# A change to a kernel

A Trainium2 kernel in raw Bass. Each change is traced through the code before it is run; then its result is given, and at the end why.

## The inputs

The reference program's inputs, by name, type and shape:

~~~text
x: float32 [32, 256, 128]
adj: float32 [32, 256, 256]
L0_gnn_epsilon: float32 []
L0_gnn_W1: float32 [128, 512]
L0_gnn_b1: float32 [512]
L0_gnn_rms_weight: float32 [512]
L0_gnn_W2: float32 [512, 128]
L0_gnn_b2: float32 [128]
L0_ffn_W_gat: float32 [128, 16]
L0_ffn_att_src: float32 [4, 4]
L0_ffn_att_dst: float32 [4, 4]
L0_ffn_b_gat: float32 [16]
L0_ffn_ln_gamma: float32 [16]
L0_ffn_ln_beta: float32 [16]
L0_ffn_W1: float32 [4, 128, 256]
L0_ffn_b1: float32 [4, 256]
L0_ffn_W2: float32 [4, 256, 128]
L0_ffn_b2: float32 [4, 128]
L0_ffn_edge_index: int32 [2, 524288]
~~~

## The kernel

This version passes the check below. Parts that the changes do not touch are left out, as marked.

~~~python
from contextlib import ExitStack
import concourse.bass as bass
from concourse import mybir
P = 128
GRAPHS, NODES, D = 32, 256, 128
H = 512
M = GRAPHS * NODES
TILES = M // P
EXPERTS, HEADS, F = 4, 4, 256
HK = HEADS * EXPERTS
EDGES = 524288
ECOLS = EDGES // P
ETILES = ECOLS + TILES
ROW = 2 * HEADS + HK
OWN = M // P
SEG, KEEP1, REAL1, GROUP2, KEEP2, SENT = 128, 56, 24, 4, 56, 320
CELL = 16
BKEYS = P * CELL
SEG_B, KEEP_B1, GROUP_B2, KEEP_B2, OWNED = 128, 40, 4, 104, 384
CHUNKS = OWNED // P
BATCH = 16
K_REAL, K_FAR = 2048, 1 << 23
SEND = 10
PART = 80
FARCOLS = (ECOLS // SEG) * KEEP1
FB = 14
GATHER = 16
ACC = HEADS + HK
LN_EPS, RMS_EPS = 1e-5, 1e-6
LOW = -1e30
HC = H // P
FC = EXPERTS * F // P
GROUP, PAIR = 2 * P, 2
ARENA = 8 * OWNED * 2 + OWNED * ROW + 12 * OWNED
GROUPS = M // GROUP
KEPT = GROUPS // 4
EO = EXPERTS * D
BLOCK, SLOTS = 3, 4
BLOCKS = (GROUPS - KEPT) // BLOCK
def build(nc, x, adj, eps, W1, b1, rms_w, W2, b2, W_gat, att_src, att_dst, b_gat, ln_g, ln_b,
          We1, be1, We2, be2, edges, out):
    fp32, i32, bf16 = mybir.dt.float32, mybir.dt.int32, mybir.dt.bfloat16
    ALU, ACT, AX = mybir.AluOpType, mybir.ActivationFunctionType, mybir.AxisListType
    ctx = ExitStack()
    with ctx:
        def sb(name, shape, dt=fp32):
            return ctx.enter_context(nc.sbuf_tensor("sb_" + name, shape, dt))
        def pb(name, shape, dt=fp32):
            return ctx.enter_context(nc.psum_tensor("ps_" + name, shape, dt))
        def sem(name):
            return ctx.enter_context(nc.semaphore(name))
        table = nc.dram_tensor("table", [M + 1, ROW], fp32, kind="Internal").ap()
        state = nc.dram_tensor("state", [M + 1, ROW], fp32, kind="Internal").ap()
# ... lines 54 to 75 left out
        outputs = nc.dram_tensor("outputs", [(GROUPS - KEPT) * P, PAIR * EO], fp32, kind="Internal").ap()
        bkeys = nc.dram_tensor("bkeys", [P * BKEYS, 1], i32, kind="Internal").ap()
        arena = sb("arena", [P, ARENA])
        def region(at):
            def take(shape, dt=fp32):
                n = 1
                for k in shape:
                    n *= k
                words = n if dt in (fp32, i32) else (n + 1) // 2
                t = arena[:, take.at:take.at + words]
                take.at += words
                assert take.at <= ARENA, take.at
                t = t if dt == fp32 else t.bitcast(dt)
                letters = "abcd"[:len(shape)]
                if len(shape) > 1:
                    t = t.rearrange(f"p ({' '.join(letters)}) -> p {' '.join(letters)}",
                                    **{c: k for c, k in zip(letters[1:], shape[1:])})
                return t
            take.at = at
            return take
        src = x2nT[:, 0:ECOLS].bitcast(i32)
        dst = x2nT[:, ECOLS:2 * ECOLS].bitcast(i32)
        take = region(0)
        sent = take([SENT])
        where = take([SENT], i32)
        adjs = take([2, 2, NODES])
        shared = take.at
        work = take([3, ECOLS // 4])
        real1 = take([ECOLS // SEG, REAL1])
        lev2 = take([ECOLS // SEG // GROUP2, KEEP2])
        rank_w = take([5, SENT])
        keys_at = 8 * OWNED * 2 + OWNED + OWNED * ROW - ECOLS
        assert take.at <= keys_at
        keys = region(keys_at)([ECOLS // SEG, SEG])
        take = region(shared)
# ... lines 111 to 117 left out
        take = region(keys_at + ECOLS)
# ... lines 119 to 122 left out
        take = region(0)
        terms = take([8, OWNED])
        ow = take([2, HEADS, OWNED])
        assert 2 * CHUNKS * 16 * OWN <= take.at
        own = take([OWNED])
        rows = take([OWNED, ROW])
        assert take.at == keys_at + ECOLS
        idxT = take([OWNED], i32)
        dloT = take([OWNED], bf16)
        take.at += OWNED // 2
        parts_at = take.at
        bi = take([OWNED], i32)
        bw = take([8, OWNED])
        backT = ow.rearrange("p a h n -> p (a h) n")
        def parts_in(at):
            return region(at)([CHUNKS, BATCH, 3, ROW], bf16)
        part_words = CHUNKS * BATCH * 3 * ROW // 2
        parts = [parts_in(parts_at), parts_in(parts_at + part_words), parts_in(8 * OWNED)]
        hot_over_terms = region(0)([CHUNKS, OWN, BATCH], bf16)
        take = region(0)
# ... lines 143 to 145 left out
        take = region(0)
        srcs = take([ETILES], i32)
        dsts = take([ETILES], i32)
        take = region(0)
# ... lines 150 to 162 left out
        valid_n = sb("valid_n", [P, 4])
# ... lines 164 to 191 left out
        late = sb("late", [P, 2 * TILES * (ROW + HK)])
        agg = late[:, 0:TILES * ROW].rearrange("p (t c) -> p t c", c=ROW)
        odd = late[0:OWN, TILES * ROW:2 * TILES * ROW].rearrange("p (t c) -> p t c", c=ROW)
        gf = late[:, 2 * TILES * ROW:TILES * (2 * ROW + HK)].rearrange("p (t c) -> p t c", c=HK)
        gw = late[:, TILES * (2 * ROW + HK):].rearrange("p (t c) -> p t c", c=HK)
        lev1 = late[:, 0:FARCOLS].rearrange("p (g n) -> p g n", n=KEEP1)
        far_i = late[:, FARCOLS:2 * FARCOLS].bitcast(i32)
        half_block = P * FB // 2
        hot_lo = [late[:, k * half_block:(k + 1) * half_block].bitcast(bf16).rearrange("p (n c) -> p n c", c=FB) for k in range(2)]
        hot_hi = [late[:, (4 + k) * half_block // 2:(5 + k) * half_block // 2].bitcast(bf16).rearrange("p (n c) -> p n c", c=FB)
                  for k in range(2)]
        hot = [late[:, 2 * TILES * ROW:2 * TILES * ROW + CHUNKS * OWN * BATCH // 2].bitcast(bf16)
               .rearrange("p (c n b) -> p c n b", c=CHUNKS, b=BATCH), hot_over_terms]
# ... lines 205 to 223 left out
        ps_B = bank_O[:, 2 * D:2 * D + 2 * ROW]
        ps_F = bank_O[:, 0:TILES]
        ps_R, ps_X = bank_S[:, 0:NODES], bank_S[:, NODES:2 * NODES]
        halfH = [ps_H[:, k, 2 * j:2 * j + 2, :].rearrange("p a b -> p (a b)") for k in range(2) for j in range(2)]
        sums = [ps_H[:, :, :, :].rearrange("p a b n -> p (a b n)").rearrange("p (g w) -> p g w", g=4), ps_four[:, :, :]]
        banks = [bank_T[:, :], bank_A[:, :]] + halfH + [bank_O[:, :], bank_S[:, :]]
        names = ["src_loaded", "prep", "sorted_", "far_ready", "sent_ready", "bzero", "iotas", "hot_built", "hot_used",
                 "far_added", "merge_in", "merge_exp", "bk_loaded", "own_prep", "own_ready", "idx_in_psum", "idx_done", "far_taken", "dlo_done", "last_loaded",
                 "terms_in_psum", "terms_ready", "own_math", "exp_in", "exp_done", "back_ready", "back_in_psum", "backT_ready",
                 "vals_made", "hots_built", "hi_ready", "rem_ready", "mid_ready", "lo_ready", "agg_in_psum", "agg_out", "odd_moved", "agg_fin", "diff_ready", "total_in_psum",
                 "redo_ready", "staged_k", "staged_i", "rows_moved", "bk_clear", "xn_ready", "adjT_in_psum", "adjT_ready", "aggT_in_psum", "aggT_ready",
                 "h_in_psum", "sq_ready", "ss_in_psum", "u_ready", "s_ready", "o_in_psum", "x1_ready",
                 "x2n_ready", "x2nT_in_psum", "x2nT_ready", "tb_in_psum", "tb_ready", "weights", "ld_gat",
                 "const_a", "const_b", "gat_w", "wcat_ready", "state_init", "pool_const",
                 "edges_loaded", "edges_ready", "zero2_done",  "idx_ready", "dstf_ready", "eq_ready", "as_in_psum",
# ... lines 239 to 246 left out
        gathered = [sem(f"gathered{p}") for p in range(2)]
        tb_stored = [sem(f"tb_stored{p}") for p in range(2)]
        src_in, dst_in, state_in, row_stored = ([sem(f"{n}{p}") for p in range(2)]
                                                for n in ("src_in", "dst_in", "state_in", "row_stored"))
        out_stored = [sem(f"out_stored{p}") for p in range(2)]
        eo_stored = [sem(f"eo_stored{p}") for p in range(2)]
        eo_loaded = [sem(f"eo_loaded{k}") for k in range(SLOTS)]
        x_t = x.rearrange("g (u q) d -> g q u d", q=P)
        adj_t = adj.rearrange("g (u q) m -> g q u m", q=P)
        out_t = out.rearrange("g (u q) d -> g q u d", q=P)
        out_g = outputs.rearrange("(g p) c -> g p c", p=P)
        out_b = outputs.rearrange("(b g p) c -> b p g c", g=BLOCK, p=P)
        tab_t = table[0:M, :].rearrange("(g u q) c -> g q u c", u=2, q=P)
        FIRST, LOOP_FROM, LOOP_TO, END = -2, 6, GRAPHS - 2, GRAPHS + 5
        def piped(eng, step):
            for i in range(FIRST, LOOP_FROM):
                step(i, i % 2)
            with eng.Fori(LOOP_FROM // 2, LOOP_TO // 2) as j:
                step(2 * j, 0)
                step(2 * j + 1, 1)
            for i in range(LOOP_TO, END):
                step(i, i % 2)
        def on(i, lag):
            return not isinstance(i, int) or 0 <= i - lag < GRAPHS
        def some(eng, semaphore, value, most=GRAPHS):
            if not isinstance(value, int):
                eng.wait_ge(semaphore, value)
            elif value > 0:
                eng.wait_ge(semaphore, value if most is None else min(value, most))
        def alone(eng):
            eng.wait_ge(s["pool_const"], 2)
        def half(i, p):
            return (i - p) // 2 if isinstance(i, int) else (i - p) >> 1
        def batch_rows(k):
            return rows.rearrange("p (c n) v -> p c n v", c=CHUNKS)[:, :, k * BATCH:(k + 1) * BATCH, :]
        COMBINE_LINKS = 1 + (EXPERTS - 1) * BLOCK * PAIR
        def combine(eng, chain, done, n, gate, first, many, outputs_of):
            eng.tensor_copy(gate[:, 0:many, :], gates[:, bass.ds(first, many), :]).then_inc(s[chain], 1)
            eng.wait_ge(s[chain], n + 1)
            for e in range(EXPERTS):
                for u in range(many):
                    row = xs[:, bass.ds(first + u, 1), :].squeeze(1)
                    if e:
                        eng.wait_ge(s[chain], n + 2 + (e - 1) * many + u)
                    last = eng.scalar_tensor_tensor(row, outputs_of(u)[:, e * D:(e + 1) * D], gate[:, u, e:e + 1], row, ALU.mult, ALU.add)
                    if e < EXPERTS - 1:
                        last.then_inc(s[chain], 1)
            last.then_inc(s[done], 1)
        block = ctx.enter_context(nc.Block())
        @block.sync
        def _(sp):
            sp.dma_start(src, edges[0, :].rearrange("(p c) -> p c", p=P)).then_inc(s["src_loaded"], 16)
            sp.dma_start(dst, edges[1, :].rearrange("(p c) -> p c", p=P)).then_inc(s["src_loaded"], 16)
            n = 0
            for to, of in (
                (w1[:, :], W1), (b1_c[:, :], b1.rearrange("(c p) -> p c", p=P)),
                (rms_c[:, :], rms_w.rearrange("(c p) -> p c", p=P)),
                (w2[:, :, :], W2.rearrange("(c p) d -> p c d", p=P)),
                (b2_r[:, :], b2[None, :]),
# ... lines 306 to 322 left out
            for k in range(8):
                sp.dma_start(bkeys.rearrange("(p c) one -> p (c one)", p=P)[:, k * 256:(k + 1) * 256], bzeros[:, :]).then_inc(s["bzero"], 16)
            def step(i, p):
                q = 1 - p
                if on(i, -2):
                    some(sp, x_loaded[p], 16 * half(i + 2, p), None)
                    sp.dma_start(xs[:, bass.ds(2 * (i + 2), 2), :], x_t[bass.ds(i + 2, 1), :, :, :][0]).then_inc(x_loaded[p], 16)
                if on(i, -1):
                    some(sp, s["adjT_in_psum"], i)
                    sp.dma_start(adjs[:, q, :, :], adj_t[bass.ds(i + 1, 1), :, :, :][0]).then_inc(adj_loaded[q], 16)
                if on(i, 5):
                    sp.wait_ge(s["tb_ready"], i - 4)
                    sp.dma_start(tab_t[bass.ds(i - 5, 1), :, :, :][0], tb[:, q, :, :]).then_inc(tb_stored[q], 16)
# ... lines 336 to 341 left out
            with nc.allow_non_contiguous_dma(reason="four columns of the table"):
                sp.dma_start(a_dst[:, :, :], table[0:M, HEADS:2 * HEADS].rearrange("(t q) c -> q t c", q=P)).then_inc(s["last_loaded"], 16)
            sp.dma_start(last_node[:, :], table[M - 1:M, :].to_broadcast([P, ROW])).then_inc(s["last_loaded"], 16)
            def ostore(g, p):
                sp.wait_ge(s["eo_used"], PAIR * g + PAIR)
                sp.dma_start(out_g[bass.ds(g, 1), :, :][0], eo[:, p, :, :].rearrange("p k c -> p (k c)")).then_inc(eo_stored[p], 16)
# ... lines 348 to 354 left out
            with sp.If(again > 0):
                sp.wait_ge(s["zero2_done"], 1)
                sp.dma_start(srcs[:, 0:ECOLS], edges[0, :].rearrange("(p c) -> p c", p=P)).then_inc(s["edges_loaded"], 16)
                sp.dma_start(dsts[:, 0:ECOLS], edges[1, :].rearrange("(p c) -> p c", p=P)).then_inc(s["edges_loaded"], 16)
                sp.dma_start(table[M:M + 1, :], zrow[0:1, :]).then_inc(s["state_init"], 16)
                sp.dma_start(state[M:M + 1, :], st0[0:1, :]).then_inc(s["state_init"], 16)
# ... lines 361 to 366 left out
            def rstore(g, n, signal):
                sp.dma_start(out_t[bass.ds(g, n), :, :, :].rearrange("g q u d -> q g u d"),
                             xs[:, bass.ds(PAIR * g, PAIR * n), :].rearrange("q (g u) d -> q g u d", g=n)).then_inc(signal, 16)
# ... lines 370 to 384 left out
        def _(pool):
# ... lines 386 to 395 left out
            pool.memset(bzeros[:, :], 0).then_inc(s["bk_clear"], 1)
            pool.iota(iota_lo[:, :, :], pattern=[[1, P], [0, FB]], base=0, channel_multiplier=0, allow_small_or_imprecise_dtypes=True).then_inc(s["iotas"], 1)
            pool.iota(iota_own[:, :], pattern=[[1, OWN]], base=0, channel_multiplier=0, allow_small_or_imprecise_dtypes=True).then_inc(s["iotas"], 1)
            pool.iota(place0[:, :], pattern=[[0, 1]], base=0, channel_multiplier=CELL, allow_small_or_imprecise_dtypes=True).then_inc(s["iotas"], 1)
            pool.iota(self_keys[:, :], pattern=[[1 << 13, OWN]], base=(K_REAL << 13) + M - 1, channel_multiplier=OWN << 13).then_inc(s["iotas"], 1)
            last_place = pool.to_reg(P * BKEYS - 1)
            pool.wait_ge(s["bzero"], 8 * 16)
            def send(j, p, n):
                pool.wait_ge(s["sent_ready"], (n >> 2) + 1)
                if not isinstance(n, int):
                    pool.wait_ge(scattered[p], 16 * SEND * n)
                pool.tensor_copy(stage_k[:, p, :], sent.bitcast(i32)[:, bass.ds(j * SEND, SEND)]).then_inc(s["staged_k"], 1)
                pool.tensor_copy(stage_w[:, p, :], where[:, bass.ds(j * SEND, SEND)]).then_inc(s["staged_k"], 1)
                both = pool.to_reg(2 * j + 2)
                alone(pool)
                pool.wait_ge(s["staged_k"], both)
                for c in range(SEND):
                    pool.indirect_dma_start(bkeys, bass.IndirectOffsetOnAxis(ap=stage_w[:, p, c:c + 1], axis=0), stage_k[:, p, c:c + 1], None,
                                            bounds_check=last_place, oob_is_err=False).then_inc(scattered[p], 16)
# ... lines 415 to 422 left out
            def fetch(j, p, n):
                pool.wait_ge(s["idx_done"], (n >> 2) + 1)
                pool.tensor_copy(stage_i[:, p, :], idxT[:, bass.ds(j * GATHER, GATHER)]).then_inc(s["staged_i"], 1)
                one = pool.to_reg(j + 1)
                alone(pool)
                pool.wait_ge(s["staged_i"], one)
                for c in range(GATHER):
                    pool.indirect_dma_start(stage_r[:, p, c, :], None, table[0:M, :], bass.IndirectOffsetOnAxis(ap=stage_i[:, p, c:c + 1], axis=0),
                                            bounds_check=last_source, oob_is_err=False).then_inc(gathered[p], 16)
            def move(j, p, n):
                pool.wait_ge(gathered[p], 16 * GATHER * (n + 1))
                pool.tensor_copy(rows[:, bass.ds(j * GATHER, GATHER), :], stage_r[:, p, :, :]).then_inc(s["rows_moved"], 1)
                pool.wait_ge(s["rows_moved"], j + 1)
            fetch(0, 0, 0)
            fetch(1, 1, 0)
            BEFORE_KEYS = (OWNED * ROW - ECOLS) // (ROW * GATHER) // 2
# ... lines 439 to 457 left out
                def gather(rows, source, column, signal):
                    pool.indirect_dma_start(rows[:, :], None, source, bass.IndirectOffsetOnAxis(ap=idx[:, column:column + 1], axis=0),
                                            bounds_check=last_row, oob_is_err=False).then_inc(signal, 16)
                def edge_tile(t, p):
                    done, indices = pool.to_reg(t + 1), pool.to_reg(2 * t + 2)
                    alone(pool)
                    pool.wait_ge(s["idx_ready"], indices)
                    gather(srow, table, 0, src_in[p])
                    gather(drow, table, 1, dst_in[p])
                    gather(strow, state, 1, state_in[p])
                    alone(pool)
                    pool.wait_ge(s["newrow_ready"], done)
                    pool.indirect_dma_start(state, bass.IndirectOffsetOnAxis(ap=sidx[:, 0:1], axis=0), newrow[:, :], None,
                                            bounds_check=last_row, oob_is_err=False).then_inc(row_stored[p], 16)
# ... lines 472 to 485 left out
        def _(pe):
# ... lines 487 to 563 left out
            def experts(g, p, outs):
                def counts(b):
                    pe.wait_ge(s["hot_built"], 4 * g + b + 1)
                    for c in range(FB):
                        last = nc.tensor.matmul(ps_F, hot_lo[b % 2][:, :, c], hot_hi[b % 2][:, :, c],
                                                start=(isinstance(g, int) and g + b + c == 0),
                                                stop=(isinstance(g, int) and g == GROUPS - 1 and b == 3 and c == FB - 1))
                    last.then_inc(s["hot_used"], 1)
                more = not isinstance(g, int) or g < GROUPS
                for k in range(PAIR):
# ... lines 574 to 604 left out
            pe.wait_ge(s["redo_ready"], 1)
            pe.wait_ge(s["rows_moved"], OWNED // GATHER)
            pe.wait_ge(s["idx_done"], CHUNKS)
            for n in range(2 * HEADS):
                for c in range(CHUNKS):
                    last = nc.tensor.transpose(banks[n % 8][:, c * P:(c + 1) * P], rows[:, c * P:(c + 1) * P, n], ident[:, :])
                last.then_inc(s["terms_in_psum"], 1)
            for k in range(2 * HEADS):
                pe.wait_ge(s["back_ready"], 1)
                pe.wait_ge(s["exp_done"], 1)
                wt = terms[:, (k + HEADS) % (2 * HEADS), :]
                for c in range(CHUNKS):
                    last = nc.tensor.transpose(banks[k][:, c * P:(c + 1) * P], wt[:, c * P:(c + 1) * P], ident[:, :])
                last.then_inc(s["back_in_psum"], 1)
            for k in range(P // BATCH):
                pe.wait_ge(s["hots_built"], k + 1)
# ... lines 621 to 632 left out
                def edge_tile(t, p, j):
                    pe.wait_ge(s["dstf_ready"], t + 1)
                    pe.wait_ge(src_in[p], 16 * j + 16)
                    nc.tensor.matmul(bank_T[:, 0:P], dstf[:, 0:1].to_broadcast([P, P]), ident[:, :], start=True, stop=True)
                    for h in range(HEADS):
                        last = nc.tensor.matmul(halfH[0][:, h * P:(h + 1) * P], srow[:, h:h + 1].to_broadcast([P, P]),
                                                ident[:, :], start=True, stop=True)
                    last.then_inc(s["as_in_psum"], 1)
                    pe.wait_ge(s["vals_ready"], t + 1)
                    nc.tensor.matmul(bank_S[:, 0:ACC], eq[:, :], vals[:, :], start=True, stop=True).then_inc(s["sum_in_psum"], 1)
                with pe.Fori(0, ETILES // 2) as j:
                    edge_tile(2 * j, 0, j)
                    edge_tile(2 * j + 1, 1, j)
        @block.scalar
        def _(act):
            act.wait_ge(s["weights"], 16 * 16)
            act.wait_ge(s["pool_const"], 2)
            def step(i, p):
                q = 1 - p
                if on(i, 1):
                    act.wait_ge(s["h_in_psum"], i)
                    some(act, s["ss_in_psum"], i - 2)
                    for c in range(HC):
                        last = nc.scalar.activation(sq[:, q, c, :], ps_H[:, q, c, :], ACT.Square, bias=b1_c[:, c:c + 1])
                    last.then_inc(s["sq_ready"], 1)
                if on(i, 0):
                    act.wait_ge(s["aggT_in_psum"], i + 1)
                    some(act, s["h_in_psum"], i - 1)
                    nc.scalar.activation(aggT[:, p, :], ps_A, ACT.Identity).then_inc(s["aggT_ready"], 1)
                if on(i, 2):
                    act.wait_ge(s["rb_in_psum"], i - 1)
                    some(act, s["x2nT_in_psum"], i - 3)
                    some(act, s["u_ready"], i - 2)
                    nc.scalar.activation(rb[:, :], ps_R, ACT.Identity).then_inc(s["rb_ready"], 1)
                if on(i, 4):
                    act.wait_ge(s["x2nT_in_psum"], i - 3)
                    some(act, s["tb_in_psum"], i - 5)
                    nc.scalar.activation(x2nTc[:, p, :], ps_X, ACT.Identity)
                    nc.scalar.activation(x2nT[:, bass.ds((i - 4) * NODES, NODES)], ps_X,
                                         ACT.Identity).then_inc(s["x2nT_ready"], 1)
                if on(i, 2):
                    act.wait_ge(s["u_ready"], i - 1)
                    some(act, s["o_in_psum"], i - 3)
                    for c in range(HC):
                        last = nc.scalar.activation(ss[:, p, c, :], uu[:, p, c, :], ACT.Silu, scale=rms_c[:, c:c + 1])
                    last.then_inc(s["s_ready"], 1)
            piped(act, step)
            def experts(g, p):
                some(act, s["eo_in_psum"], 2 * g - 2, None)
                for e in range(EXPERTS):
                    act.wait_ge(s["hh_in_psum"], 4 * g + e + 1)
                    for c in range(2):
                        last = nc.scalar.activation(hh[p][:, 2 * e + c, :], halfH[e][:, c * GROUP:(c + 1) * GROUP], ACT.Gelu,
                                                    bias=be1_c[:, 2 * e + c:2 * e + c + 1])
                    last.then_inc(s["hh_ready"], 1)
# ... lines 688 to 691 left out
                experts(2 * j + 1, 1)
            for n in range(8):
                act.wait_ge(s["terms_in_psum"], n + 1)
                nc.scalar.activation(terms[:, n, :], banks[n][:, 0:OWNED], ACT.Identity).then_inc(s["terms_ready"], 1)
            act.wait_ge(s["exp_in"], 1)
            nc.scalar.activation(terms[:, 0:HEADS, :], terms[:, 0:HEADS, :], ACT.Exp).then_inc(s["exp_done"], 1)
            for k in range(2 * HEADS):
                act.wait_ge(s["back_in_psum"], k + 1)
                nc.scalar.activation(backT[:, k, :], banks[k][:, 0:OWNED], ACT.Identity).then_inc(s["backT_ready"], 1)
            act.wait_ge(s["vals_made"], 1)
            def hi(k):
                if k >= 3:
                    act.wait_ge(s["agg_in_psum"], k - 2)
                nc.scalar.activation(parts[k % 3][:, :, :, 0, :], batch_rows(k), ACT.Identity).then_inc(s["hi_ready"], 1)
            hi(0)
            hi(1)
            for k in range(P // BATCH):
                act.wait_ge(s["rem_ready"], k + 1)
                nc.scalar.activation(parts[k % 3][:, :, :, 1, :], batch_rows(k), ACT.Identity).then_inc(s["mid_ready"], 1)
                if k + 2 < P // BATCH:
                    hi(k + 2)
# ... lines 713 to 734 left out
        def _(dve):
            V = nc.vector
            prep_n = [0]
            def plink(ins):
                prep_n[0] += 1
                ins.then_inc(s["prep"], 1)
                dve.wait_ge(s["prep"], prep_n[0])
            dve.wait_ge(s["src_loaded"], 32)
            w = [work[:, k, :] for k in range(3)]
            for c in range(4):
                kc = keys.rearrange("p g n -> p (g n)")[:, c * ECOLS // 4:(c + 1) * ECOLS // 4].bitcast(i32)
                sc_, dc = (m[:, c * ECOLS // 4:(c + 1) * ECOLS // 4] for m in (src, dst))
                plink(V.tensor_scalar(w[0], dc, float(M), None, ALU.is_lt))
                V.reduce_sum(valid_n[:, c:c + 1], w[0], AX.X)
                plink(V.scalar_tensor_tensor(w[1], sc_, float(M - 1), w[0], ALU.is_lt, ALU.mult))
                plink(V.tensor_tensor(w[2], w[0], w[1], ALU.subtract))
                plink(V.scalar_tensor_tensor(w[2], dc, float(K_FAR), w[2], ALU.add, ALU.mult))
                plink(V.tensor_tensor(w[0], sc_, w[1], ALU.mult))
                plink(V.tensor_tensor(w[2].bitcast(i32), w[2], w[0], ALU.add))
                plink(V.scalar_tensor_tensor(dc, dc, float(K_REAL), w[1], ALU.add, ALU.mult))
                plink(V.scalar_tensor_tensor(kc, dc, 13, w[2].bitcast(i32), ALU.logical_shift_left, ALU.bitwise_or))
            sorts = [0]
            def top(sources, outs, passes):
                for n in range(passes):
                    marks = []
                    for x_, o in zip(sources, outs):
                        V.max(o[:, 8 * n:8 * n + 8], x_).then_inc(s["sorted_"], 1)
                        sorts[0] += 1
                        marks.append(sorts[0])
                    for x_, o, mark in zip(sources, outs, marks):
                        dve.wait_ge(s["sorted_"], mark)
                        V.match_replace(x_, o[:, 8 * n:8 * n + 8], x_, 0.0).then_inc(s["sorted_"], 1)
                        sorts[0] += 1
                    dve.wait_ge(s["sorted_"], sorts[0])
            def take_keys(first, past):
                for g in range(0, ECOLS // SEG, 4):
                    top([keys[:, g + u, :] for u in range(4)], [lev1[:, g + u, first:past] for u in range(4)], (past - first) // 8)
# ... lines 772 to 779 left out
            V.memset(same[:, 0:1], 0.0)
            dve.wait_ge(s["iotas"], 4)
            for k in range(SENT // PART):
                first, past = k * PART, (k + 1) * PART
# ... lines 784 to 793 left out
                plink(V.tensor_tensor(place[:, at], place[:, at], bad[:, at], ALU.add))
                V.tensor_scalar(where[:, at], place[:, at], place0[:, 0:1], None, ALU.add).then_inc(s["sent_ready"], 1)
            setup = [0]
            def link1(ins):
                setup[0] += 1
                ins.then_inc(s["setup_chain"], 1)
                dve.wait_ge(s["setup_chain"], setup[0])
# ... lines 801 to 805 left out
            for k in range(2):
                link1(V.tensor_tensor(watt[:, k, :], wcat[:, 2 * HEADS:ROW], att_r[:, k, :], ALU.mult))
                V.reduce_sum(wcat[:, k * HEADS:(k + 1) * HEADS],
                             watt[:, k, :].rearrange("p (h k) -> p h k", h=HEADS), AX.X).then_inc(s["wcat_ready"], 1)
            link1(V.memset(var[:, :], 1.0))
            def link(name, value, ins):
                ins.then_inc(s[name], 1)
                dve.wait_ge(s[name], value)
            def mean_var(k, n, src, stats, mvs):
                for u in range(2):
                    last = V.bn_stats(stats[:, u, :], src[u])
                last.then_inc(s[f"{k}_stats"], 1)
                alone(dve)
                dve.wait_ge(s[f"{k}_stats"], n)
                for u in range(2):
                    last = V.bn_aggr(mvs[:, u, :], stats[:, u, :])
                last.then_inc(s[f"{k}_mv"], 1)
            def rsqrt(name, v, y, w, scratch, count, fillers=()):
                n, fillers = [0], list(fillers)
                def chain(ins):
                    n[0] += 1
                    ins.then_inc(s[name], 1)
                    if fillers:
                        fillers.pop(0)()
                    dve.wait_ge(s[name], count * NEWTON_LINKS + n[0])
# ... lines 831 to 841 left out
            NEWTON_LINKS = 10
            def tiles(g):
                return [xs[:, bass.ds(2 * g + u, 1), :].squeeze(1) for u in range(2)]
# ... lines 845 to 865 left out
                    def table_out():
                        dve.wait_ge(s["tb_in_psum"], i - 4)
                        some(dve, tb_stored[q], 16 * half(i - 5, q), None)
                        V.tensor_copy(tb[:, q, :, :], ps_B.rearrange("p (u c) -> p u c", u=2)).then_inc(s["tb_ready"], 1)
                    fillers.append(table_out)
                if on(i, -2):
                    def load_stats():
                        alone(dve)
                        dve.wait_ge(x_loaded[p], 16 * half(i + 2, p) + 16)
                        V.bn_stats(st[:, 0, :], tiles(i + 2)[0])
                    def aggregate():
                        alone(dve)
                        dve.wait_ge(s["ln1_stats"], i + 3)
                        V.bn_aggr(mv[:, p, 0, :], st[:, 0, :])
# ... lines 880 to 921 left out
            def slink(ins):
                own_n[0] += 1
                ins.then_inc(s["own_prep"], 1)
                dve.wait_ge(s["own_prep"], own_n[0])
# ... lines 926 to 964 left out
            def hot_block(b, k):
                if not isinstance(b, int) or b < FARCOLS // FB:
                    some(dve, s["hot_used"], b - 1, None)
                    V.tensor_tensor(hot_lo[k], far_lo[:, bass.ds(b * FB, FB)].unsqueeze(1).to_broadcast([P, P, FB]),
                                    iota_lo[:, :, :], ALU.is_equal)
                    V.tensor_tensor(hot_hi[k], far_hi[:, bass.ds(b * FB, FB)].unsqueeze(1).to_broadcast([P, OWN, FB]),
                                    iota_lo[:, 0:OWN, :], ALU.is_equal).then_inc(s["hot_built"], 1)
            def hots(g):
                for k in range(PAIR):
                    hot_block(4 * g + 2 * k + 2, 0)
                    if not isinstance(g, int) or g > 0:
                        eout(g - 1, k)
                    hot_block(4 * g + 2 * k + 3, 1)
            def eout(g, k):
                dve.wait_ge(s["eo_in_psum"], PAIR * g + k + 1)
                V.tensor_tensor(eout.to(g, k), obank[k], be2_r[:, :], ALU.add).then_inc(s["eo_used"], 1)
            def in_buffer(p):
                return lambda g, k: eo[:, p, k, :]
            def kept(g, k):
                return eo_kept[:, bass.ds(PAIR * (g - GROUPS + KEPT) + k, 1), :].squeeze(1)
# ... lines 985 to 1000 left out
            hots(GROUPS - 1)
            eout(GROUPS - 1, 0)
            eout(GROUPS - 1, 1)
            dve.wait_ge(s["hot_used"], 4 * GROUPS)
            V.tensor_copy(far[:, :], ps_F).then_inc(s["far_added"], 1)
            dve.wait_ge(s["far_added"], 1)
            V.reduce_sum(count[:, 1:2], valid_n[:, :], AX.X)
            slink(V.reduce_sum(count[:, 2:3], far[:, :], AX.X))
            slink(V.tensor_tensor(count[:, 3:4], count[:, 0:1], count[:, 1:2], ALU.add))
            slink(V.tensor_tensor(count[:, 3:4], count[:, 3:4], count[:, 2:3], ALU.subtract))
            V.tensor_scalar(count[:, 3:4], count[:, 3:4], float(OWN - OWNED), None, ALU.add).then_inc(s["diff_ready"], 1)
            dve.wait_ge(s["total_in_psum"], 1)
            V.tensor_scalar(redo[:, :], bank_S[:, 0:1], 0.5, None, ALU.is_gt).then_inc(s["redo_ready"], 1)
            far_s, far_h = last_node[:, 0:HEADS], last_node[:, 2 * HEADS:ROW]
            NH = [P, TILES, HEADS]
# ... lines 1016 to 1025 left out
            def hots_of(k):
                for c in range(CHUNKS):
                    last = V.tensor_tensor(hot[k % 2][:, c, :, :],
                                           dloT[:, c * P + BATCH * k:c * P + BATCH * (k + 1)].unsqueeze(1).to_broadcast([P, OWN, BATCH]),
                                           iota_batch, ALU.is_equal)
                last.then_inc(s["hots_built"], 1)
            slink(V.tensor_copy(iota_batch, iota_own[:, :].unsqueeze(2).to_broadcast([P, OWN, BATCH])))
            hots_of(0)
            SH = [P, HEADS, OWNED]
            def each(m):
                return m.unsqueeze(1).to_broadcast(SH)
            a_s, a_d = terms[:, 0:HEADS, :], terms[:, HEADS:2 * HEADS, :]
            w0, w1_ = (ow[:, k, :, :] for k in range(2))
            dve.wait_ge(s["terms_ready"], 8)
            slink(V.tensor_tensor(a_d, a_d, each(self_), ALU.mult))
            for h in range(HEADS):
# ... lines 1042 to 1049 left out
            slink(V.tensor_tensor(a_s, a_s, w0, ALU.add))
            slink(V.tensor_tensor(w1_, w1_, w0, ALU.add))
            slink(V.scalar_tensor_tensor(a_s, a_s, 0.2, a_s, ALU.mult, ALU.max))
            slink(V.scalar_tensor_tensor(w1_, w1_, 0.2, w1_, ALU.mult, ALU.max))
            V.tensor_tensor(a_s, a_s, w1_, ALU.subtract).then_inc(s["exp_in"], 1)
            V.tensor_tensor(a_d, w1_, each(self_), ALU.mult).then_inc(s["back_ready"], 1)
            dve.wait_ge(s["backT_ready"], 8)
            for h in range(HEADS):
                at = slice(2 * HEADS + h * EXPERTS, 2 * HEADS + (h + 1) * EXPERTS)
                V.tensor_tensor(rows[:, :, at], rows[:, :, at],
                                backT[:, HEADS + h, :].unsqueeze(2).to_broadcast([P, OWNED, EXPERTS]), ALU.mult)
            V.tensor_copy(rows[:, :, 0:2 * HEADS].rearrange("p n k -> p k n"), backT).then_inc(s["vals_made"], 1)
            def remainder(k):
                dve.wait_ge(s["hi_ready"], k + 1)
                V.tensor_tensor(batch_rows(k), batch_rows(k), parts[k % 3][:, :, :, 0, :], ALU.subtract).then_inc(s["rem_ready"], 1)
            def lowest(k):
                dve.wait_ge(s["mid_ready"], k + 1)
                V.tensor_tensor(parts[k % 3][:, :, :, 2, :], batch_rows(k), parts[k % 3][:, :, :, 1, :], ALU.subtract).then_inc(s["lo_ready"], 1)
            def take_bank(k):
                dve.wait_ge(s["agg_in_psum"], k + 1)
                by_part = sums[k % 2][0:OWN, :, 0:4 * 3 * ROW].rearrange("p g (t u s v) -> p g t u s v", u=2, s=3, v=ROW)
                tiles_ = slice(BATCH // 2 * k, BATCH // 2 * (k + 1))
                outs = [m[0:OWN, tiles_, :].rearrange("p (g t) v -> p g t v", g=4) for m in (agg, odd)]
                for u, o in enumerate(outs):
                    last = V.reduce_sum(o, by_part[:, :, :, u, :, :].rearrange("p g t s v -> p g t v s"), AX.X)
                last.then_inc(s["agg_out"], 1)
            hots_of(1)
            remainder(0)
            for k in range(P // BATCH):
                if k + 1 < P // BATCH:
                    remainder(k + 1)
                lowest(k)
                if k >= 1:
# ... lines 1083 to 1090 left out
            V.tensor_tensor(old_m, old_m, a_dst[:, :, :], ALU.subtract)
            V.tensor_tensor(far_e[:, :, :], far_e[:, :, :], a_dst[:, :, :], ALU.subtract).then_inc(s["merge_in"], 1)
            dve.wait_ge(s["merge_exp"], 1)
            V.tensor_tensor(den_n, den_n, old_m, ALU.mult)
# ... lines 1095 to 1105 left out
            with dve.If(again > 0):
                V.memset(zero2[:, :], 0.0).then_inc(s["zero2_done"], 1)
                dve.wait_ge(s["edges_loaded"], 32)
                V.tensor_scalar(srcs[:, 0:ECOLS], srcs[:, 0:ECOLS], M - 1, None, ALU.min).then_inc(s["edges_ready"], 1)
                V.tensor_scalar(dsts[:, 0:ECOLS], dsts[:, 0:ECOLS], M, None, ALU.min).then_inc(s["edges_ready"], 1)
                dve.wait_ge(s["edges_ready"], 2)
                dve.wait_ge(s["iota_done"], 2)
                LINKS = 11
                def edge_tile(t, p, j):
                    k = [0]
                    def chain(ins):
                        k[0] += 1
                        ins.then_inc(s["edge_chain"], 1)
                        dve.wait_ge(s["edge_chain"], LINKS * t + k[0])
                    some(dve, row_stored[1 - p], 16 * j + 16 * p, None)
                    V.tensor_copy(idx[:, 0:1], srcs[:, bass.ds(t, 1)]).then_inc(s["idx_ready"], 1)
                    V.tensor_copy(idx[:, 1:2], dsts[:, bass.ds(t, 1)]).then_inc(s["idx_ready"], 1)
                    V.tensor_copy(dstf[:, :], dsts[:, bass.ds(t, 1)]).then_inc(s["dstf_ready"], 1)
                    dve.wait_ge(s["dstf_ready"], t + 1)
                    dve.wait_ge(s["as_in_psum"], t + 1)
                    V.tensor_scalar(eq[:, :], bank_T[:, 0:P], dstf[:, 0:1], None, ALU.is_equal).then_inc(s["eq_ready"], 1)
                    dve.wait_ge(s["eq_ready"], t + 1)
                    chain(V.tensor_scalar(pen[:, :], eq[:, :], -1.0, -LOW, ALU.add, ALU.mult))
                    chain(V.tensor_tensor(masked[:, :, :], halfH[0].rearrange("p (h n) -> p h n", h=HEADS),
                                          pen[:, :].unsqueeze(1).to_broadcast([P, HEADS, P]), ALU.add))
                    chain(V.reduce_max(small[:, 0, :], masked[:, :, :], AX.X))
                    for signal in (src_in, dst_in, state_in):
                        dve.wait_ge(signal[p], 16 * j + 16)
                    V.tensor_tensor(small[:, 1, :], srow[:, 0:HEADS], drow[:, HEADS:2 * HEADS], ALU.add)
                    chain(V.tensor_tensor(small[:, 0, :], small[:, 0, :], drow[:, HEADS:2 * HEADS], ALU.add))
                    chain(V.scalar_tensor_tensor(small[:, 6:8, :], small[:, 0:2, :], 0.2, small[:, 0:2, :], ALU.mult, ALU.max))
                    chain(V.tensor_tensor(newrow[:, 0:HEADS], small[:, 6, :], strow[:, 0:HEADS], ALU.max))
                    V.tensor_tensor(small[:, 2, :], small[:, 7, :], newrow[:, 0:HEADS], ALU.subtract)
                    V.tensor_tensor(small[:, 3, :], strow[:, 0:HEADS], newrow[:, 0:HEADS], ALU.subtract).then_inc(s["mnew_ready"], 1)
                    chain(V.tensor_tensor(masked[:, 0, :], eq[:, :], lower[:, :], ALU.mult))
                    chain(V.reduce_sum(lead[:, 0:1], masked[:, 0, :], AX.X))
                    chain(V.tensor_scalar(lead[:, 1:2], lead[:, 0:1], 1.0, float(1 << 20), ALU.min, ALU.mult))
                    V.tensor_tensor(sidx[:, :], lead[:, 1:2], dstf[:, :], ALU.add)
                    dve.wait_ge(s["ee_ready"], t + 1)
                    V.tensor_copy(vals[:, 0:HEADS], small[:, 4, :])
                    V.tensor_tensor(vals[:, HEADS:ACC].rearrange("p (h k) -> p h k", h=HEADS),
                                    srow[:, 2 * HEADS:ROW].rearrange("p (h k) -> p h k", h=HEADS),
                                    small[:, 4, :].unsqueeze(2).to_broadcast([P, HEADS, EXPERTS]), ALU.mult).then_inc(s["vals_ready"], 1)
                    V.tensor_tensor(newrow[:, HEADS:2 * HEADS], strow[:, HEADS:2 * HEADS], small[:, 5, :], ALU.mult)
                    chain(V.tensor_tensor(newrow[:, 2 * HEADS:ROW].rearrange("p (h k) -> p h k", h=HEADS),
                                          strow[:, 2 * HEADS:ROW].rearrange("p (h k) -> p h k", h=HEADS),
                                          small[:, 5, :].unsqueeze(2).to_broadcast([P, HEADS, EXPERTS]), ALU.mult))
                    dve.wait_ge(s["sum_in_psum"], t + 1)
                    chain(V.tensor_tensor(newrow[:, HEADS:ROW], newrow[:, HEADS:ROW], bank_S[:, 0:ACC], ALU.add))
                    V.tensor_copy(lead[:, 2:3], lead[:, 0:1]).then_inc(s["newrow_ready"], 1)
                    assert k[0] == LINKS, k[0]
# ... lines 1157 to 1163 left out
            def glink(ins):
                gates_n[0] += 1
                ins.then_inc(s["gate_chain"], 1)
                dve.wait_ge(s["gate_chain"], gates_n[0])
            def heads(t):
                return t.rearrange("p t (h k) -> p t h k", h=HEADS)
            def over(t, shape, axis):
                return t.unsqueeze(axis).to_broadcast(shape)
# ... lines 1172 to 1202 left out
            glink(V.reduce_max(mean, sc[:, :, :], AX.X))
            V.tensor_tensor(sc[:, :, :], sc[:, :, :], over(mean, [P, TILES, EXPERTS], 2), ALU.subtract).then_inc(s["gates_e"], 1)
            dve.wait_ge(s["gates_exp"], 1)
            glink(V.tensor_tensor(gates[:, :, :], gates[:, :, :], cnt, ALU.mult))
            glink(V.reduce_sum(mean, gates[:, :, :], AX.X))
            glink(V.reciprocal(mean, mean))
            V.tensor_tensor(gates[:, :, :], gates[:, :, :], over(mean, [P, TILES, EXPERTS], 2), ALU.mult).then_inc(s["gates_ready"], 1)
            dve.wait_ge(s["gates_ready"], 1)
            with dve.Fori(0, BLOCKS // SLOTS) as j:
# ... lines 1212 to 1215 left out
_INS = ["x", "adj", "L0_gnn_epsilon", "L0_gnn_W1", "L0_gnn_b1", "L0_gnn_rms_weight", "L0_gnn_W2", "L0_gnn_b2",
        "L0_ffn_W_gat", "L0_ffn_att_src", "L0_ffn_att_dst", "L0_ffn_b_gat", "L0_ffn_ln_gamma", "L0_ffn_ln_beta",
        "L0_ffn_W1", "L0_ffn_b1", "L0_ffn_W2", "L0_ffn_b2", "L0_ffn_edge_index"]
def kernel(**inputs):
# ... lines 1220 to 1225 left out
    for name in _INS:
# ... lines 1227 to 1230 left out
        args.append(nc.dram_tensor(f"in_{name}", a.shape, mb.dt.from_np(a.dtype), kind="ExternalInput").ap())
    args.append(nc.dram_tensor("out_x", (GRAPHS, NODES, D), mb.dt.float32, kind="ExternalOutput").ap())
# ... lines 1233 to 1236 left out
~~~

## The check

Each version is built for the chip and then run in the instruction-level simulator with its race detector on. The run must end, and the outputs must be finite and agree with the reference within bounds. A version can fail by a data race, a semaphore race, a deadlock, NaN or inf, wrong values, a read of memory that it has not written, or a refusal by the build. The simulator fills memory that was never written with NaN and refuses most reads of bytes that still belong to an earlier tile. The race detector takes semaphore waits and drains, with what follows from them, as order. Queue order serves between TensorE's matmuls and transposes, except in the row-tile case below; on another engine it does not order a compute instruction's write after an earlier compute instruction's read, whatever the distance. It also counts as data races, when nothing orders them, two engines on one PSUM bank and 32-partition quadrant, reads included; two matmuls from different row tiles of one tiling mode into one bank and quadrant; and two Pool instructions in which different Q7 cores both read or both write the same 16 partitions, the cores being counted from each operand's start partition. A wait on an engine's compute instruction covers its earlier compute instructions. Most reads of SBUF or PSUM bytes last written under another tensor's name are refused, padding included.

## Change 1, to the kernel above

~~~diff
--- before.py
+++ after.py
@@ -11,6 +11,7 @@
 EDGES = 524288
 ECOLS = EDGES // P
 ETILES = ECOLS + TILES
+QUARTER = ECOLS // 4
 ROW = 2 * HEADS + HK
 OWN = M // P
 SEG, KEEP1, REAL1, GROUP2, KEEP2, SENT = 128, 56, 24, 4, 56, 320
@@ -100,7 +101,8 @@
         where = take([SENT], i32)
         adjs = take([2, 2, NODES])
         shared = take.at
-        work = take([3, ECOLS // 4])
+        work = take([3, QUARTER])
+        valid = take([4, QUARTER])
         real1 = take([ECOLS // SEG, REAL1])
         lev2 = take([ECOLS // SEG // GROUP2, KEEP2])
         rank_w = take([5, SENT])
@@ -133,7 +135,6 @@
         parts_at = take.at
         bi = take([OWNED], i32)
         bw = take([8, OWNED])
-        backT = ow.rearrange("p a h n -> p (a h) n")
         def parts_in(at):
             return region(at)([CHUNKS, BATCH, 3, ROW], bf16)
         part_words = CHUNKS * BATCH * 3 * ROW // 2
@@ -195,6 +196,7 @@
         gf = late[:, 2 * TILES * ROW:TILES * (2 * ROW + HK)].rearrange("p (t c) -> p t c", c=HK)
         gw = late[:, TILES * (2 * ROW + HK):].rearrange("p (t c) -> p t c", c=HK)
         lev1 = late[:, 0:FARCOLS].rearrange("p (g n) -> p g n", n=KEEP1)
+        counted = late[:, 2 * FARCOLS:2 * FARCOLS + QUARTER]
         far_i = late[:, FARCOLS:2 * FARCOLS].bitcast(i32)
         half_block = P * FB // 2
         hot_lo = [late[:, k * half_block:(k + 1) * half_block].bitcast(bf16).rearrange("p (n c) -> p n c", c=FB) for k in range(2)]
@@ -227,9 +229,9 @@
         halfH = [ps_H[:, k, 2 * j:2 * j + 2, :].rearrange("p a b -> p (a b)") for k in range(2) for j in range(2)]
         sums = [ps_H[:, :, :, :].rearrange("p a b n -> p (a b n)").rearrange("p (g w) -> p g w", g=4), ps_four[:, :, :]]
         banks = [bank_T[:, :], bank_A[:, :]] + halfH + [bank_O[:, :], bank_S[:, :]]
-        names = ["src_loaded", "prep", "sorted_", "far_ready", "sent_ready", "bzero", "iotas", "hot_built", "hot_used",
+        names = ["valid_ready", "valid_counted", "prep", "sorted_", "far_ready", "sent_ready", "bzero", "iotas", "hot_built", "hot_used",
                  "far_added", "merge_in", "merge_exp", "bk_loaded", "own_prep", "own_ready", "idx_in_psum", "idx_done", "far_taken", "dlo_done", "last_loaded",
-                 "terms_in_psum", "terms_ready", "own_math", "exp_in", "exp_done", "back_ready", "back_in_psum", "backT_ready",
+                 "terms_in_psum", "terms_ready", "own_math", "exp_in", "exp_done", "back_ready", "back_in_psum", "weights_back", "maxima_back",
                  "vals_made", "hots_built", "hi_ready", "rem_ready", "mid_ready", "lo_ready", "agg_in_psum", "agg_out", "odd_moved", "agg_fin", "diff_ready", "total_in_psum",
                  "redo_ready", "staged_k", "staged_i", "rows_moved", "bk_clear", "xn_ready", "adjT_in_psum", "adjT_ready", "aggT_in_psum", "aggT_ready",
                  "h_in_psum", "sq_ready", "ss_in_psum", "u_ready", "s_ready", "o_in_psum", "x1_ready",
@@ -250,6 +252,7 @@
                                                 for n in ("src_in", "dst_in", "state_in", "row_stored"))
         out_stored = [sem(f"out_stored{p}") for p in range(2)]
         eo_stored = [sem(f"eo_stored{p}") for p in range(2)]
+        quarter_loaded = [sem(f"quarter_loaded{k}") for k in range(4)]
         eo_loaded = [sem(f"eo_loaded{k}") for k in range(SLOTS)]
         x_t = x.rearrange("g (u q) d -> g q u d", q=P)
         adj_t = adj.rearrange("g (u q) m -> g q u m", q=P)
@@ -295,8 +298,10 @@
         block = ctx.enter_context(nc.Block())
         @block.sync
         def _(sp):
-            sp.dma_start(src, edges[0, :].rearrange("(p c) -> p c", p=P)).then_inc(s["src_loaded"], 16)
-            sp.dma_start(dst, edges[1, :].rearrange("(p c) -> p c", p=P)).then_inc(s["src_loaded"], 16)
+            for c in range(4):
+                for k, m in enumerate((src, dst)):
+                    sp.dma_start(m[:, c * QUARTER:(c + 1) * QUARTER],
+                                 edges[k, :].rearrange("(p c) -> p c", p=P)[:, c * QUARTER:(c + 1) * QUARTER]).then_inc(quarter_loaded[c], 16)
             n = 0
             for to, of in (
                 (w1[:, :], W1), (b1_c[:, :], b1.rearrange("(c p) -> p c", p=P)),
@@ -611,7 +616,8 @@
                 last.then_inc(s["terms_in_psum"], 1)
             for k in range(2 * HEADS):
                 pe.wait_ge(s["back_ready"], 1)
-                pe.wait_ge(s["exp_done"], 1)
+                if k == HEADS:
+                    pe.wait_ge(s["exp_done"], 1)
                 wt = terms[:, (k + HEADS) % (2 * HEADS), :]
                 for c in range(CHUNKS):
                     last = nc.tensor.transpose(banks[k][:, c * P:(c + 1) * P], wt[:, c * P:(c + 1) * P], ident[:, :])
@@ -645,6 +651,11 @@
                     edge_tile(2 * j + 1, 1, j)
         @block.scalar
         def _(act):
+            for c in range(4):
+                act.wait_ge(s["valid_ready"], c + 1)
+                if c:
+                    act.wait_ge(s["valid_counted"], c)
+                nc.scalar.activation(counted, valid[:, c, :], ACT.Identity, accum_out=valid_n[:, c:c + 1]).then_inc(s["valid_counted"], 1)
             act.wait_ge(s["weights"], 16 * 16)
             act.wait_ge(s["pool_const"], 2)
             def step(i, p):
@@ -695,9 +706,12 @@
                 nc.scalar.activation(terms[:, n, :], banks[n][:, 0:OWNED], ACT.Identity).then_inc(s["terms_ready"], 1)
             act.wait_ge(s["exp_in"], 1)
             nc.scalar.activation(terms[:, 0:HEADS, :], terms[:, 0:HEADS, :], ACT.Exp).then_inc(s["exp_done"], 1)
-            for k in range(2 * HEADS):
+            for k in range(HEADS, 2 * HEADS):
                 act.wait_ge(s["back_in_psum"], k + 1)
-                nc.scalar.activation(backT[:, k, :], banks[k][:, 0:OWNED], ACT.Identity).then_inc(s["backT_ready"], 1)
+                nc.scalar.activation(rows[:, :, k], banks[k][:, 0:OWNED], ACT.Identity).then_inc(s["weights_back"], 1)
+            for k in range(HEADS):
+                nc.scalar.activation(rows[:, :, k], banks[k][:, 0:OWNED], ACT.Identity).then_inc(s["maxima_back"], 1)
+            act.wait_ge(s["maxima_back"], HEADS)
             act.wait_ge(s["vals_made"], 1)
             def hi(k):
                 if k >= 3:
@@ -739,19 +753,20 @@
                 prep_n[0] += 1
                 ins.then_inc(s["prep"], 1)
                 dve.wait_ge(s["prep"], prep_n[0])
-            dve.wait_ge(s["src_loaded"], 32)
             w = [work[:, k, :] for k in range(3)]
             for c in range(4):
-                kc = keys.rearrange("p g n -> p (g n)")[:, c * ECOLS // 4:(c + 1) * ECOLS // 4].bitcast(i32)
-                sc_, dc = (m[:, c * ECOLS // 4:(c + 1) * ECOLS // 4] for m in (src, dst))
-                plink(V.tensor_scalar(w[0], dc, float(M), None, ALU.is_lt))
-                V.reduce_sum(valid_n[:, c:c + 1], w[0], AX.X)
-                plink(V.scalar_tensor_tensor(w[1], sc_, float(M - 1), w[0], ALU.is_lt, ALU.mult))
-                plink(V.tensor_tensor(w[2], w[0], w[1], ALU.subtract))
+                dve.wait_ge(quarter_loaded[c], 32)
+                at = slice(c * QUARTER, (c + 1) * QUARTER)
+                kc = keys.rearrange("p g n -> p (g n)")[:, at].bitcast(i32)
+                sc_, dc, vc = src[:, at], dst[:, at], valid[:, c, :]
+                V.tensor_scalar(vc, dc, float(M), None, ALU.is_lt).then_inc(s["valid_ready"], 1)
+                dve.wait_ge(s["valid_ready"], c + 1)
+                plink(V.scalar_tensor_tensor(w[1], sc_, float(M - 1), vc, ALU.is_lt, ALU.mult))
+                V.tensor_tensor(w[0], sc_, w[1], ALU.mult)
+                plink(V.tensor_tensor(w[2], vc, w[1], ALU.subtract))
                 plink(V.scalar_tensor_tensor(w[2], dc, float(K_FAR), w[2], ALU.add, ALU.mult))
-                plink(V.tensor_tensor(w[0], sc_, w[1], ALU.mult))
+                V.scalar_tensor_tensor(dc, dc, float(K_REAL), w[1], ALU.add, ALU.mult)
                 plink(V.tensor_tensor(w[2].bitcast(i32), w[2], w[0], ALU.add))
-                plink(V.scalar_tensor_tensor(dc, dc, float(K_REAL), w[1], ALU.add, ALU.mult))
                 plink(V.scalar_tensor_tensor(kc, dc, 13, w[2].bitcast(i32), ALU.logical_shift_left, ALU.bitwise_or))
             sorts = [0]
             def top(sources, outs, passes):
@@ -1004,6 +1019,7 @@
             dve.wait_ge(s["hot_used"], 4 * GROUPS)
             V.tensor_copy(far[:, :], ps_F).then_inc(s["far_added"], 1)
             dve.wait_ge(s["far_added"], 1)
+            dve.wait_ge(s["valid_counted"], 4)
             V.reduce_sum(count[:, 1:2], valid_n[:, :], AX.X)
             slink(V.reduce_sum(count[:, 2:3], far[:, :], AX.X))
             slink(V.tensor_tensor(count[:, 3:4], count[:, 0:1], count[:, 1:2], ALU.add))
@@ -1053,12 +1069,12 @@
             slink(V.scalar_tensor_tensor(w1_, w1_, 0.2, w1_, ALU.mult, ALU.max))
             V.tensor_tensor(a_s, a_s, w1_, ALU.subtract).then_inc(s["exp_in"], 1)
             V.tensor_tensor(a_d, w1_, each(self_), ALU.mult).then_inc(s["back_ready"], 1)
-            dve.wait_ge(s["backT_ready"], 8)
             for h in range(HEADS):
                 at = slice(2 * HEADS + h * EXPERTS, 2 * HEADS + (h + 1) * EXPERTS)
-                V.tensor_tensor(rows[:, :, at], rows[:, :, at],
-                                backT[:, HEADS + h, :].unsqueeze(2).to_broadcast([P, OWNED, EXPERTS]), ALU.mult)
-            V.tensor_copy(rows[:, :, 0:2 * HEADS].rearrange("p n k -> p k n"), backT).then_inc(s["vals_made"], 1)
+                dve.wait_ge(s["weights_back"], h + 1)
+                last = V.tensor_tensor(rows[:, :, at], rows[:, :, at],
+                                       rows[:, :, HEADS + h].unsqueeze(2).to_broadcast([P, OWNED, EXPERTS]), ALU.mult)
+            last.then_inc(s["vals_made"], 1)
             def remainder(k):
                 dve.wait_ge(s["hi_ready"], k + 1)
                 V.tensor_tensor(batch_rows(k), batch_rows(k), parts[k % 3][:, :, :, 0, :], ALU.subtract).then_inc(s["rem_ready"], 1)
@@ -1073,6 +1089,7 @@
                 for u, o in enumerate(outs):
                     last = V.reduce_sum(o, by_part[:, :, :, u, :, :].rearrange("p g t s v -> p g t v s"), AX.X)
                 last.then_inc(s["agg_out"], 1)
+            dve.wait_ge(s["maxima_back"], HEADS)
             hots_of(1)
             remainder(0)
             for k in range(P // BATCH):
~~~

### Trace

**Step 1. The hunks in order.**
- `QUARTER = ECOLS // 4` = 1024, with ECOLS = 4096.
- Arena: `valid = take([4, QUARTER])` goes after `work`, moving `real1`, `lev2` and `rank_w` up.
- `backT`, a view of `ow`, is gone.
- `counted`: 1024 words of `late` from 2*FARCOLS.
- Semaphores: `valid_ready`, `valid_counted`, `weights_back`, `maxima_back` and `quarter_loaded[0..3]` arrive; `src_loaded` and `backT_ready` go.
- sync: `src` and `dst` load in four column quarters.
- tensor: `exp_done` is waited only at `k == HEADS`.
- scalar: a counting prologue with `accum_out`; the transposed banks go directly into `rows[:, :, k]`.
- vector: a reordered key chain, a wait on `valid_counted`, products that read `rows[:, :, HEADS + h]`, a moved `vals_made`, and a wait on `maxima_back`.

**Step 2. Does the arena still hold?** `sent` 320, `where` 320 and `adjs` 1024 give `shared` = 1664. `work` ends at 4736, `valid` at 8832, `real1` (32*24) at 9600, `lev2` (8*56) at 10048, `rank_w` (5*320) at 11648. With ROW = 24, `keys_at` = 6144 + 384 + 9216 - 4096 = 11648. `assert take.at <= keys_at` holds with equality, so `rank_w` stops exactly where `keys` begins.

**Step 3. Quarter loads.** Each `quarter_loaded[c]` receives two DMAs of 16, and the vector engine waits for 32, the full sum of both. No later DMA shares that semaphore, so a partial count cannot stand in for a missing one. Sources are contiguous runs of 1024 elements per partition. Any unseen use of `src_loaded` is not settled by printed lines; its printed wait was removed with its increments.

**Step 4. The key chain, c = 0, 1, 3.** `vc` is written, raises `valid_ready` to c+1, and is waited. `w[1]` is linked. `w[0] = sc_ * w[1]` is not linked, but the following link on `w[2] = vc - w[1]` covers it. `w[2]` takes the original `dc` in the K_FAR instruction and is waited; only then does `dc` get overwritten, unlinked. Could the key instruction read `dc` too early? The link on the sum into `w[2]` comes after that overwrite on the same engine and covers it. At c = 1, rewriting `w[1]` follows the wait on quarter 0's final link, which covers all its readers. The arithmetic is the former one: `dc` is multiplied after both old uses, and the former `w[0]` mask is now `vc`.

**Step 5. The scalar counting.** For c = 0, `act.wait_ge(s["valid_ready"], 1)` orders the read after the vector write. From c = 1, `act.wait_ge(s["valid_counted"], c)` orders the overwrite of `counted`. `valid_n[:, c:c + 1]` gets one column each, a sum of 1024 ones and zeros, exact in fp32. The Trainium skill's ScalarE table page says the accumulator output adds the fp32 results along the free dimension, so this replaces the reduction. SBUF operands are legal. The reader waits `valid_counted` 4 before `V.reduce_sum(count[:, 1:2], valid_n[:, :], AX.X)`. No cycle: the vector engine never waits for this count before making all four quarters.

**Step 6. Does `counted` overlap something live?** FARCOLS = 32*56 = 1792, so it is words 3584..4608 of 5120 in `late`. `lev1` is 0..1792, `far_i` 1792..3584, `hot_lo` 0..1792, `hot_hi` 1792..2688. `hot[0]` is 3072 plus 3*64*16/2 = 1536, up to 4608: an overlap. Its first writer is `hots_of(0)`, on the vector engine after the `valid_counted` 4 wait. `gf` and `gw` are of the later phase. Ordered, for the printed views.

**Step 7. Does a later arena view hit `valid` while the scalar engine reads it?** Views from `region(shared)` start at 1664 and are left out, so their writers cannot be named. A first pipeline write over 4736..8832 by the vector engine, with no scalar result before it, would be unordered; a write by the scalar engine itself would need a chain too. Writers behind any scalar signal of the pipeline, such as `sq_ready`, are covered, because a wait on that engine's instruction covers its earlier ones. This remains an open place, not a finding.

**Step 8. The tensor loop without early `exp_done`.** k = 0..3 takes `terms` rows 4..7, that is `a_d`, whose last write raises `back_ready`. k = 4..7 takes rows 0..3, which the Exp rewrites; the wait at k = 4 orders them. Are the banks free? The vector engine waited `terms_ready` 8 before any of this, so every scalar read of the banks precedes `back_ready`. Exp on rows 0..3 can run beside transposes of rows 4..7: disjoint bytes.

**Step 9. Scalar writes into `rows`.** First k = 4: `back_in_psum` 5 implies `exp_done`, which precedes in the scalar engine anyway. Column 4 was last read by the first transposes, finished before `terms_in_psum`. The writes for k = 5, 6, 7 fill columns 5 to 7 while the vector engine may write columns 8..23; strided, yet no common byte. The k = 0..3 copies have no wait of their own, but `back_in_psum` 8 was already met, covering banks 0..3. Values land where the old `backT` copy put them: column k holds bank k.

**Step 10. The vector products.** h = 0 waits `weights_back` 1, raised by k = 4; it reads column 4. h = 3 waits 4, raised by k = 7; it reads column 7. Each count has one engine raising it in program order. `vals_made` now sits on the last product.

**Step 11. Readers of full `rows`.** `hi(0)` reads all 24 columns. Columns 8..23 follow `vals_made`; columns 4..7 do too, because the vector engine waited `weights_back` 4; columns 0..3 are scalar-written and covered by `act.wait_ge(s["maxima_back"], HEADS)`. `remainder(0)` follows `hi_ready` 1, and so all three.

**Step 12. Reuse of `terms` and `ow`.** `hots_of(1)` fills words 0..1536, rows 0..3 of `terms`. Their last readers are transposes k = 4..7; `weights_back` 4 implies `back_in_psum` 8. `parts[2]` at 3072..4800 overlies `ow`, last read by the vector engine before `vals_made`, which the scalar engine waits. The aggregation's matmuls reuse the banks; their part waits are left out, but every part increment follows the maxima copies.

**Step 13. Weighing.** No printed line yields a fault. The open place is `valid` under the unseen views of `region(shared)`. The riskiest printed access is the scalar read of columns 0..3 in `hi(0)` after its own copies, closed by `act.wait_ge(s["maxima_back"], HEADS)`. The forecast is that the version passes.

Verdict before the run: it passes the check (chance of passing: 77 in 100).

### Result

The version passed the check.

## Why change 1 passed

A near version failed with a data race:

~~~text
RaceCondition: Single-core race (core 0)
READ(sb_arena) without proper synchronization with prior op WRITE(sb_arena) which is Activation instruction #658, but this READ is only synchronized with Activation instructions through #657.
Prior Instruction I-3220 : ACT Activation out=[dt.float32@sb_arena_set+6528:[[19968, 128], [24, 384]]] in=[dt.float32@ps_four_set:[[2048, 128], [1, 384]], 0, 1, 0] func=ActivationFunctionType.Identity  update:S[maxima_back]++1
[cut]
~~~

From that version to this one:

~~~diff
--- before.py
+++ after.py
@@ -712,4 +712,5 @@
             for k in range(HEADS):
                 nc.scalar.activation(rows[:, :, k], banks[k][:, 0:OWNED], ACT.Identity).then_inc(s["maxima_back"], 1)
+            act.wait_ge(s["maxima_back"], HEADS)
             act.wait_ge(s["vals_made"], 1)
             def hi(k):
~~~

The place most easily broken is `hi(0)`, which reads all 24 columns of `rows` on the engine that has just written columns 0 to 3. `act.wait_ge(s["maxima_back"], HEADS)` keeps it right.

The near version differs only by lacking that line. Its message names the unordered write: an Activation on `sb_arena` at 6528, step 24, count 384, updating `maxima_back`. `rows` starts at 3072 + 3072 + 384 = 6528, so this is column 0, the k = 0 copy. The read was synchronized only through #657, one short of it. That fits a reader relying on `vals_made`: the vector engine reaches it after `weights_back` 4, which covers columns 4 to 7 but no maxima copy. The message cuts off the reader; likely it is `hi(0)`, since `remainder(0)` stands behind the vector engine's own `maxima_back` wait.

The deciding rule comes from the message: a read needs a wait, or an explicit drain, that reaches its writer. That it holds even on the same engine follows from the repair, which is a wait in the scalar engine's own queue. The Trainium skill's VectorE page agrees in kind, treating a same-engine read after write as needing a semaphore. In the kernel before the change, the vector engine wrote columns 0 to 7 itself and raised `vals_made` on that copy, so that wait alone covered them.

On a chip. No chip run of this version is shown, and a pass in the simulator leaves that open.

The trace in hindsight. Steps 9 and 11 decided it: the first notes that the k = 0 to 3 copies write columns of `rows`, the second closes the read of those columns with the wait that the near version lacks. Step 13 names the same access as the riskiest. 

Step 7 rests on left-out lines, the views of `region(shared)`, and step 3 leaves unseen uses of `src_loaded` open. The pass settles both for the simulator: no race on `valid` was reported there, and no wait was left without its increment.

To carry over. When a copy moves from one engine to the engine that next reads the result, check that a wait or an explicit drain on the reader's engine reaches the copy: of the reader's engine's own writes, a handshake through another engine covers only those that the other engine's waits reach.
